# Graph neural network with several message-passing layers over typed, weighted edges

A Trainium2 kernel in raw Bass, and a series of changes to it. Each change is traced through the code, then its result is given.

The kernel sorts the edges by node into rounds, with one gather of up to 128 rows per round, and keeps edges beyond `CAP` in spill windows. In each of seven passes Pool gathers table rows into the eight slots of `G`, DVE folds them into an accumulator, and `acc_done` paces the two together with the SP loads of `slot_idx`. Between passes ACT fills `tile_in`, PE transposes into `ps_T` and multiplies into the five `ps_o` banks, and ACT or DVE reads the banks back; Pool scatters the staged rows to DRAM tables. The loops that stage tiles run in trips of `UN = 5` tiles over two buffer slots. Semaphores counted per tile or per round order the engines, and `Chain` orders DVE's own dependent instructions.

## The inputs

The reference program's inputs, by name, type and shape:

~~~text
x: float32 [3125, 256]
src: int32 [50000]
dst: int32 [50000]
edge_attr_64: float32 [50000, 64]
edge_type_8: int32 [50000]
edge_weight: float32 [50000]
L0_gnn_weight: float32 [8, 256, 256]
L0_gnn_h_bias: float32 [256]
L0_gnn_loop_weight: float32 [256, 256]
L1_gnn_W1_self: float32 [256, 512]
L1_gnn_W1_neigh: float32 [256, 512]
L1_gnn_b1: float32 [512]
L1_gnn_W2_pool: float32 [512, 512]
L1_gnn_b2_pool: float32 [512]
L1_gnn_W2_self: float32 [512, 512]
L1_gnn_W2_neigh: float32 [512, 512]
L1_gnn_b2: float32 [512]
L1_gnn_W3_neigh: float32 [512, 512]
L1_gnn_b3: float32 [512]
L1_gnn_W4_self: float32 [512, 512]
L1_gnn_W4_neigh: float32 [512, 512]
L1_gnn_b4: float32 [512]
L1_gnn_W_fc: float32 [512, 256]
L1_gnn_b_fc: float32 [256]
L2_gnn_weight: float32 [256, 256]
L3_gnn_weight: float32 [320, 256]
L3_gnn_bias: float32 [256]
~~~

## The kernel

This version passes the check below. Parts that the changes do not touch are left out, as marked.

~~~python
from contextlib import ExitStack
import numpy as np
import concourse.bass as bass
from concourse import mybir
F32 = mybir.dt.float32
BF16 = mybir.dt.bfloat16
I32 = mybir.dt.int32
ALU = mybir.AluOpType
ACT = mybir.ActivationFunctionType
P = 128
UN = 5
def build_gnn(nc, x_in, src_in, dst_in, attr_in, type_in, weight_in,
              w0_in, b0_in, loop_in,
              w1s_in, w1n_in, b1_in, wp_in, bp_in, w2s_in, w2n_in, b2_in, w3_in, b3_in,
              w4s_in, w4n_in, b4_in, wfc_in, bfc_in, wl2_in, wl3_in, bl3_in, out):
    N, D = x_in.shape
    (E,) = src_in.shape
    R = w0_in.shape[0]
    HID = w1s_in.shape[1]
    DE = attr_in.shape[1]
    T = 5 * (-(-N // (P * 5)))
    NP = T * P
    TI = T // UN
    CAP = 41
    SPW = 32
    GB = 8
    ROUNDS = 2 * GB * (-(-(CAP + E // P) // (2 * GB)))
    RI = ROUNDS // (2 * GB)
    RC = ROUNDS + CAP
    EP = max(p for p in range(1, P + 1) if E % p == 0)
    EC = E // EP
    HC = 40
    HS = EC // HC
    assert EC % HC == 0 and HS % 2 == 0
    ZROW = NP
    REC = 3 * SPW + 3
    SPILLS = T + -(-E // SPW)
    KD, KH = D // P, HID // P
    EPS = 1e-5
    HALF = float(np.float32(0.5) ** np.float32(0.5))
    SLOTS2 = [u % 2 for u in range(UN)]
    USES = [3, 2]
    with ExitStack() as ctx:
        def sb(name, shape, dt=F32):
            return ctx.enter_context(nc.sbuf_tensor(name, shape, dt))
        def sem(name):
            return ctx.enter_context(nc.semaphore(name))
        def sems(prefix, names):
            return {n: sem(f"{prefix}_{n}") for n in names.split()}
        def dram(name, shape, dt=F32):
            return nc.dram_tensor(name, shape, dt)
# ... lines 52 to 64 left out
        H = sb("H", [P, T, HID])
        G = sb("G", [P, GB, HID])
# ... lines 67 to 119 left out
        ps_T = [ctx.enter_context(nc.psum_tensor(f"ps_T{i}", [P, HID], F32)) for i in range(2)]
        ps_o = [ctx.enter_context(nc.psum_tensor(f"ps_o{i}", [P, HID], F32)) for i in range(5)]
        ps_m = ctx.enter_context(nc.psum_tensor("ps_m", [P, HID], F32))
# ... lines 123 to 154 left out
        def fold_buf(i):
            a = KH * D + i * KH * HID
            return Hflat[:, a:a + KH * HID].rearrange("p (k n) -> p k n", k=KH)
# ... lines 158 to 169 left out
        L = {"t0": sems("t0", f"{made} {sent} kept"), "tm": sems("tm", f"{sent} kept"),
# ... lines 171 to 176 left out
        SPL = [sems(f"spl{n}", "dve load row") for n in range(7)]
# ... lines 178 to 183 left out
        PER_PASS = GB + ROUNDS
        MARKS = 20
        mark = sb("mark", [1, MARKS])
        HOT0 = 3
        SPB_AT, SPB_PER = 2, 13
        EA_AT, EA_PER = 2, 9
        FOLD = [(w4s_in, [(f_wfc, f_F, 0, D)]),
# ... lines 191 to 196 left out
        FOLD_BIAS = {1: ((2, 3), [biasA]), 4: ((0, 1), [biasC, biasB])}
        FOLDED = sum(v.shape[0] // P * len(outs) for v, outs in FOLD) + 3
        class Chain:
            def __init__(self, eng, s):
                self.eng, self.sem, self.base, self.n = eng, s, 0, 0
            def __call__(self, ins):
                ins.then_inc(self.sem, 1)
                self.n += 1
            def sync(self):
                self.eng.wait_ge(self.sem, self.base + self.n)
            def link(self, ins):
                self(ins)
                self.sync()
        def w(eng, s, v):
            if not isinstance(v, int) or v > 0:
                eng.wait_ge(s, v)
        def apart(eng):
            eng.nop(nofuse=True)
        def loop(eng, n, body, chain=None):
            start = chain.n if chain else 0
            body(0)
            per = chain.n - start if chain else 0
            with eng.Fori(1, n) as i:
                if chain:
                    chain.base, chain.n = i * per + start, 0
                body(i)
            if chain:
                chain.base, chain.n = 0, start + n * per
        def lag(u):
            return 1 if u == 0 else 2
        def slot_uses(i, u):
            return i * USES[u % 2] + u // 2
        block = ctx.enter_context(nc.Block())
        @block.sync
        def _(sp):
# ... lines 232 to 256 left out
            def row_numbers(n):
                kind = 1 if n == 0 else 0
                def body(i):
                    for h in range(2):
                        w(sp, acc_done, n * PER_PASS + i * 2 * GB + h * GB)
                        sp.dma_start(slot_idx[:, h, :], idx[:, kind, bass.ds(i * 2 * GB + h * GB, GB)])\
                            .then_inc(rows_in[h], 16)
                loop(sp, RI, body)
            sp.wait_ge(pr["flat"], 1)
            for n in range(7):
# ... lines 267 to 275 left out
        def _(po):
# ... lines 277 to 301 left out
            def windows(i):
                for u in range(UN):
                    if u == 0:
                        w(po, pr["flat"], 0 if isinstance(i, int) else i)
                        po.tensor_copy(pool_at[:, :], win_at[:, bass.ds(i * UN, UN)]).then_inc(pr["at"], 1)
                        po.wait_ge(pr["at"], i + 1)
                    apart(po)
                    po.indirect_dma_start(out=win[:, u, :], out_offset=None, in_=rec_row,
                                          in_offset=bass.IndirectOffsetOnAxis(ap=pool_at[:, u:u + 1], axis=1))\
                        .then_inc(win_in[u], 16)
            loop(po, TI, windows)
            po.wait_ge(pr["flat"], TI)
            with po.Fori(0, T) as t:
                n = po.value_load(small_i[0:1, 1, bass.ds(t, 1)], min_val=0, max_val=SPILLS)
                first = po.value_load(small_i[0:1, 2, bass.ds(t, 1)], min_val=0, max_val=SPILLS)
                with po.If(n):
                    with po.Fori(0, n) as j:
                        q = nc.s_assert_within(po.snap(first + j), 0, SPILLS - 1, skip_runtime_bounds_check_because="the windows counted by this program are below their bound")
                        po.wait_ge(spb["dve"], 1 + SPB_PER * q + SPB_AT)
                        apart(po)
                        po.indirect_dma_start(out=sp_win[:, :], out_offset=None, in_=rec_row,
                                              in_offset=bass.IndirectOffsetOnAxis(ap=sp_at[:, :], axis=1))\
                            .then_inc(spb["window"], 16)
                        po.wait_ge(spb["dve"], 1 + SPB_PER * q + SPB_PER)
                        po.dma_start(spill[bass.ds(q, 1), :, :].rearrange("q p c -> p (q c)"), sp_rec[:, :])\
                            .then_inc(spb["stored"], 16)
                        po.wait_ge(spb["stored"], q * 16 + 16)
            q_total = po.value_load(small_i[0:1, 3, 0:1], min_val=0, max_val=SPILLS)
            def scatter(ph, table, width, **bound):
                S = L[ph]
                def body(i):
                    for u in range(UN):
                        s = u % 2
                        if u == 0:
                            w(po, S["sent0"], 48 * i)
                            w(po, S["sent1"], 32 * i)
                            po.tensor_copy(pool_at[:, :], node_of[:, bass.ds(i * UN, UN)]).then_inc(S["at"], 1)
                            po.wait_ge(S["at"], i + 1)
                        po.wait_ge(S["out"], i * UN + u + 1)
                        apart(po)
                        po.indirect_dma_start(out=table, out_offset=bass.IndirectOffsetOnAxis(ap=pool_at[:, u:u + 1], axis=0),
                                              in_=stage[:, s, 0:width], in_offset=None, **bound).then_inc(S[f"sent{s}"], 16)
                loop(po, TI, body)
                po.wait_ge(S["sent0"], 48 * TI)
                po.wait_ge(S["sent1"], 32 * TI)
            def gathers(n, table, width):
                def body(i):
                    for h in range(2):
                        po.wait_ge(rows_in[h], (n * RI + i + 1) * 16)
                        for u in range(GB):
                            po.wait_ge(acc_done, n * PER_PASS + i * 2 * GB + h * GB + u + 1)
                            apart(po)
                            po.indirect_dma_start(out=G[:, u, 0:width], out_offset=None, in_=table,
                                                  in_offset=bass.IndirectOffsetOnAxis(ap=slot_idx[:, h, u:u + 1], axis=0))\
                                .then_inc(gather_in[u], 16)
                loop(po, RI, body)
                S = SPL[n]
                with po.If(q_total):
                    with po.Fori(0, q_total) as q:
                        po.wait_ge(S["dve"], q * (2 * SPW) + 1)
                        po.dma_start(sp_rec[:, :], spill[bass.ds(q, 1), :, :].rearrange("q p c -> p (q c)"))\
                            .then_inc(S["load"], 16)
                        with po.Fori(0, SPW) as j:
                            po.wait_ge(S["dve"], (q * SPW + j) * 2 + 2)
                            apart(po)
                            po.indirect_dma_start(out=G[:, 0, 0:width], out_offset=None, in_=table,
                                                  in_offset=bass.IndirectOffsetOnAxis(ap=sp_idx[:, :], axis=0))\
                                .then_inc(S["row"], 16)
            S = L["t0"]
            def table0_and_attributes(i):
                for u in range(UN):
                    s = u % 2
                    if u == 0:
                        w(po, S["sent0"], 48 * i)
                        w(po, S["sent1"], 32 * i)
                        w(po, ea["sum"], i * UN)
                        po.tensor_copy(pool_at[:, :], node_of[:, bass.ds(i * UN, UN)]).then_inc(S["at"], 1)
                        po.tensor_copy(pool_at2[:, :], attr_at[:, bass.ds(i * UN, UN)]).then_inc(S["at"], 1)
                        po.wait_ge(S["at"], i * 2 + 2)
                    w(po, ea["sum"], i * UN + u + 1 - lag(u))
                    apart(po)
                    po.indirect_dma_start(out=attr_win[s], out_offset=None, in_=attr_row,
                                          in_offset=bass.IndirectOffsetOnAxis(ap=pool_at2[:, u:u + 1], axis=1))\
                        .then_inc(ea[f"in{s}"], 16)
                    po.wait_ge(S["out"], (i * UN + u + 1) * 4)
                    apart(po)
                    po.indirect_dma_start(out=table0[:, :], out_offset=bass.IndirectOffsetOnAxis(ap=pool_at[:, u:u + 1], axis=0),
                                          in_=stage[:, s, :], in_offset=None).then_inc(S[f"sent{s}"], 16)
            loop(po, TI, table0_and_attributes)
            with po.If(q_total):
                with po.Fori(0, q_total) as q:
                    po.wait_ge(ea["dve"], q * EA_PER + 1)
                    po.dma_start(sp_rec[:, :], spill[bass.ds(q, 1), :, :].rearrange("q p c -> p (q c)"))\
                        .then_inc(ea["load"], 16)
                    po.wait_ge(ea["dve"], q * EA_PER + 1 + EA_AT)
                    apart(po)
                    po.indirect_dma_start(out=sp_attr, out_offset=None, in_=attr_row,
                                          in_offset=bass.IndirectOffsetOnAxis(ap=sp_at[:, :], axis=1))\
                        .then_inc(ea["window"], 16)
            po.wait_ge(S["sent0"], 48 * TI)
            po.wait_ge(S["sent1"], 32 * TI)
            gathers(0, table0[:, :].rearrange("n (r f) -> (n r) f", r=R), D)
            for ph, n, table, width in (("tm", 1, table_h, D), ("thp", 2, table_hp, HID), ("tv", 3, table_y, HID),
# ... lines 405 to 409 left out
        def _(act):
            ch = Chain(act, act_chain)
            def roots(n):
                act.wait_ge(ln_var, n + 1)
                act.activation(std[:, :], std[:, :], ACT.Sqrt).then_inc(ln_std, 1)
            def tile_turned(S, T_, s):
                act.wait_ge(S["turned"], T_ + 1)
                act.activation(tile_T[:, s, :], ps_T[s][:, :], ACT.Copy).then_inc(S["lhs"], 1)
# ... lines 418 to 420 left out
            S = L["t0"]
            act.wait_ge(ln_ready, 1)
            def table0_tiles(i):
                for u in range(UN):
                    T_, s = i * UN + u, u % 2
                    w(act, S["turned"], T_ + 1 - lag(u))
                    apart(act)
                    act.activation(tile_in[:, s, 0:D], x[:, T_, :], ACT.Relu, bias=nmr[:, bass.ds(T_, 1)],
                                   scale=rstd[:, bass.ds(T_, 1)]).then_inc(S["in"], 1)
                    w(act, S["mm"], (T_ + 1 - lag(u)) * 5)
                    act.wait_ge(S["turned"], T_ + 1)
                    act.activation(tile_T[:, s, 0:D], ps_T[s][:, 0:D], ACT.Copy).then_inc(S["lhs"], 1)
                    w(act, S[f"sent{s}"], slot_uses(i, u) * 16)
                    for c in range(4):
                        act.wait_ge(S["mm"], T_ * 5 + c + 1)
                        act.activation(stage[:, s, c * HID:(c + 1) * HID], ps_o[c][:, :], ACT.Copy).then_inc(S["out"], 1)
            loop(act, TI, table0_tiles)
            act.wait_ge(ea["done"], 1)
            act.wait_ge(S["mm"], 5 * T)
            act.wait_ge(ld["zero"], 16 * 7)
# ... lines 441 to 478 left out
            S = L["tm"]
            act.wait_ge(ln_ready, 2)
            def rows_h(i):
                for u in range(UN):
                    T_, s = i * UN + u, u % 2
                    w(act, S[f"sent{s}"], slot_uses(i, u) * 16)
                    apart(act)
                    act.activation(stage[:, s, 0:D], x[:, T_, :], ACT.Relu, bias=nmr[:, bass.ds(T_, 1)],
                                   scale=rstd[:, bass.ds(T_, 1)]).then_inc(S["out"], 1)
                    act.activation(H[:, T_, 0:D], x[:, T_, :], ACT.Relu, bias=nmr[:, bass.ds(T_, 1)],
                                   scale=rstd[:, bass.ds(T_, 1)]).then_inc(S["kept"], 1)
            loop(act, TI, rows_h)
            S = L["thp"]
            act.wait_ge(passed, 2)
            def pool_tiles(i):
                for u in range(UN):
                    T_, s = i * UN + u, u % 2
                    w(act, S["turned"], T_ + 1 - lag(u))
                    apart(act)
                    act.activation(tile_in[:, s, :], H[:, T_, :], ACT.Copy).then_inc(S["in"], 1)
            loop(act, TI, pool_tiles)
            S = L["ty"]
            act.wait_ge(L["thp"]["mm"], T)
            def y_tiles(i):
                for u in range(UN):
                    T_, s = i * UN + u, u % 2
                    w(act, S["turned"], T_ + 1 - lag(u))
                    apart(act)
                    act.activation(tile_in[:, s, :], H[:, T_, :], ACT.Copy).then_inc(S["in"], 1)
                    w(act, S["mm"], T_ + 1 - lag(u))
                    tile_turned(S, T_, s)
                    act.wait_ge(S["mm"], T_ + 1)
                    apart(act)
                    act.activation(H[:, T_, :], ps_o[u][:, :], ACT.Copy).then_inc(S["out"], 1)
            loop(act, TI, y_tiles)
            S = L["tv"]
            act.wait_ge(passed, 3)
            def max_tiles(i):
                for u in range(UN):
                    T_, s = i * UN + u, u % 2
                    w(act, S["turned"], T_ + 1 - lag(u))
                    apart(act)
                    act.activation(tile_in[:, s, :], acc512[:, T_, :], ACT.Copy).then_inc(S["in"], 1)
                    w(act, S[f"sent{s}"], slot_uses(i, u) * 16)
                    act.wait_ge(S["kept"], T_ + 1)
                    apart(act)
                    act.activation(stage[:, s, 0:HID], H[:, T_, :], ACT.Copy).then_inc(S["out"], 1)
            loop(act, TI, max_tiles)
            roots(2)
            S = L["t2"]
            act.wait_ge(ln_ready, 3)
            def table2_tiles(i):
                for u in range(UN):
                    T_, s = i * UN + u, u % 2
                    w(act, S["turned"], T_ + 1 - lag(u))
                    apart(act)
                    act.activation(tile_in[:, s, 0:D], x[:, T_, :], ACT.Relu, bias=nmr[:, bass.ds(T_, 1)],
                                   scale=rstd[:, bass.ds(T_, 1)]).then_inc(S["in"], 1)
                    w(act, S[f"sent{s}"], slot_uses(i, u) * 16)
                    act.wait_ge(S["mm"], T_ + 1)
                    act.activation(stage[:, s, 0:D], ps_o[u][:, 0:D], ACT.Copy).then_inc(S["out"], 1)
            loop(act, TI, table2_tiles)
            roots(3)
            S = L["t3"]
            act.wait_ge(ln_ready, 4)
            def rows3(i):
                for u in range(UN):
                    T_, s = i * UN + u, u % 2
                    w(act, S[f"sent{s}"], slot_uses(i, u) * 16)
                    apart(act)
                    act.activation(stage[:, s, 0:D], x[:, T_, :], ACT.Relu, bias=nmr[:, bass.ds(T_, 1)],
                                   scale=rstd[:, bass.ds(T_, 1)]).then_inc(S["out"], 1)
            loop(act, TI, rows3)
            S = L["ro"]
            act.wait_ge(passed, 7)
            def last_tiles(i):
                for u in range(UN):
                    T_, s = i * UN + u, u % 2
                    w(act, S["turned"], T_ + 1 - lag(u))
                    apart(act)
                    act.activation(tile_in[:, s, 0:D], acc256[:, T_, :], ACT.Copy).then_inc(S["in"], 1)
                    act.activation(tile_in[:, s, D:D + DE], attr_sum[:, T_, :], ACT.Copy).then_inc(S["in"], 1)
            loop(act, TI, last_tiles)
        @block.tensor
        def _(pe):
            pe.wait_ge(pr["const"], 8)
            def histogram(a):
                def body(i):
                    for s in range(2):
                        pe.wait_ge(pr["hot"], HOT0 + a * 2 * HS + i * 4 + s * 2 + 2)
                        for c in range(HC):
                            first = isinstance(i, int) and s == 0 and c == 0
                            mm = pe.matmul(ps_o[a][0:T, 0:P], hi_hot[:, s, c, :], lo_hot[:, s, c, :],
                                           start=first, stop=c == HC - 1, skip_group_check=True)
                        mm.then_inc(pr["hist"], 1)
                loop(pe, HS // 2, body)
# ... lines 575 to 582 left out
            def turn(S, T_, s, widths, lhs_per, n_in=1):
                pe.wait_ge(S["in"], (T_ + 1) * n_in)
                for k, width in enumerate(widths):
                    mm = pe.transpose(ps_T[s][0:width, k * P:(k + 1) * P], tile_in[:, s, k * P:k * P + width], ident[:, :])
                mm.then_inc(S["turned"], 1)
                pe.wait_ge(S["lhs"], (T_ + 1) * lhs_per)
            S = L["t0"]
# ... lines 590 to 637 left out
                    def add(a, right, width, first, last=False):
                        for k in range(KH):
                            mm = pe.matmul(ps_m[:, 0:width], f_bias[:, a, k, :], right[:, k, 0:width],
                                           start=first and k == 0, stop=last and k == KH - 1, skip_group_check=True)
                        return mm
                    def add_row(r, width):
                        return pe.matmul(ps_m[:, 0:width], ones_row[:, :], f_row[0:1, r, 0:width],
                                         start=False, stop=True, skip_group_check=True)
# ... lines 646 to 659 left out
            def product(ph, widths, weights, wide, lhs_per=1, n_in=1, row=None, free="out"):
                S = L[ph]
                def body(i):
                    for u in range(UN):
                        T_, s = i * UN + u, u % 2
                        w(pe, S["lhs"], (T_ + 1 - lag(u)) * lhs_per)
                        turn(S, T_, s, widths, lhs_per, n_in)
                        w(pe, S[free], T_ + 1 - UN)
                        for k, width in enumerate(widths):
                            mm = pe.matmul(ps_o[u][:, 0:wide], tile_T[0:width, s, k * P:(k + 1) * P], weights[0:width, k, :],
                                           start=k == 0, stop=row is None and k == len(widths) - 1)
                        if row is not None:
                            mm = pe.matmul(ps_o[u][:, 0:wide], ones_row[:, :], row, start=False, stop=True)
                        mm.then_inc(S["mm"], 1)
                loop(pe, TI, body)
                pe.wait_ge(S[free], T)
            pe.wait_ge(fo["out"], out_n)
            product("thp", [P] * KH, w_hp, HID)
            product("ty", [P] * KH, w_y, HID, row=biasC[0:1, :])
            product("tv", [P] * KH, w_v, HID, free="kept")
            pe.wait_ge(ld["l2"], 16)
            product("t2", [P] * KD, wl2, D)
# ... lines 682 to 684 left out
        def _(ve):
            ch = Chain(ve, dve_chain)
            marks = (mark[:, k:k + 1] for k in range(MARKS))
            bc = lambda a, n: a.unsqueeze(2).to_broadcast([a.shape[0], a.shape[1], n])
            ve.wait_ge(pr["const"], 8)
# ... lines 690 to 709 left out
            for a in range(2):
                def hot(i):
                    for s in range(2):
                        w(ve, pr["hist"], a * HS + i * 2 + s - 1 if a else (i * 2 + s - 1))
                        at = bass.ds((i * 2 + s) * HC, HC)
                        ve.tensor_tensor(lo_hot[:, s, :, :], bc(edge_b[:, 2 * a, at], P),
                                         iota_b[0:EP, :].unsqueeze(1).to_broadcast([EP, HC, P]), ALU.is_equal)\
                            .then_inc(pr["hot"], 1)
                        ve.tensor_tensor(hi_hot[:, s, :, :], bc(edge_b[:, 2 * a + 1, at], T),
                                         iota_b[0:EP, 0:T].unsqueeze(1).to_broadcast([EP, HC, T]), ALU.is_equal)\
                            .then_inc(pr["hot"], 1)
                loop(ve, HS // 2, hot)
            ve.wait_ge(pr["hist"], 2 * HS)
            ch(ve.tensor_copy(hist[:, 0, :], ps_o[0][0:T, 0:P]))
# ... lines 724 to 728 left out
            ve.tensor_copy(tot[:, 0:1], hist[:, 2, P - 1:P]).then_inc(pr["sums"], 1)
            ch(ve.tensor_scalar(sp_f[0:T, 0:1], part_f[0:T, :], -float(P), 4095.0, ALU.mult, ALU.add))
            ch.link(ve.tensor_tensor(hist[:, 3, :], hist[:, 2, :], hist[:, 0, :], ALU.subtract))
            ch.link(ve.scalar_tensor_tensor(out=hist[:, 7, :], in0=hist[:, 5, :], scalar=sp_f[0:T, 0:1],
# ... lines 733 to 782 left out
            ve.wait_ge(pr["norm"], 2)
            ch(ve.reciprocal(norm_in[:, :], normtmp[:, 0, :]))
            ch.link(ve.reciprocal(norm_out[:, :], normtmp[:, 1, :]))
            def flatten(i):
                for u in range(UN):
                    t = i * UN + u
                    apart(ve)
                    off = ve.value_load(small_i[0:1, 0, bass.ds(t, 1)], min_val=0, max_val=ROUNDS)
                    at = bass.ds(off, CAP)
                    ve.wait_ge(win_in[u], (i + 1) * 16)
                    rec = win[:, u, :].rearrange("p (j c) -> p j c", c=3)
                    recf = win[:, u, :].bitcast(F32).rearrange("p (j c) -> p j c", c=3)
                    ch.link(ve.tensor_scalar(mask[:, 0, :], iota_f[:, 0:CAP], degf[:, bass.ds(t, 1)], None, ALU.is_lt))
                    ch(ve.scalar_tensor_tensor(out=tmpw[:, 0, :], in0=rec[:, :, 0], scalar=-float(ZROW),
                                               in1=mask[:, 0, :], op0=ALU.add, op1=ALU.mult))
                    ch(ve.scalar_tensor_tensor(out=tmpw[:, 1, :], in0=rec[:, :, 1], scalar=-float(ZROW * R),
                                               in1=mask[:, 0, :], op0=ALU.add, op1=ALU.mult))
                    ch(ve.tensor_tensor(wt[:, at], recf[:, :, 2], mask[:, 0, :], ALU.mult))
                    ch.sync()
                    ch(ve.tensor_scalar(idx[:, 0, at], tmpw[:, 0, :], float(ZROW), None, ALU.add))
                    ch(ve.tensor_scalar(idx[:, 1, at], tmpw[:, 1, :], float(ZROW * R), None, ALU.add))
                    ch(ve.tensor_copy(round_tile[0:1, at], sp_tile[0:1, bass.ds(t, 1)].to_broadcast([1, CAP])))
                    ch.sync()
                ve.memset(mask[:, 1, :], 0.0).then_inc(pr["flat"], 1)
            loop(ve, TI, flatten, ch)
            ve.memset(next(marks), 0.0).then_inc(spb["dve"], 1)
            t_start = ch.n
            with ve.Fori(0, T) as t:
                ch.base, ch.n = t * 2 + t_start, 0
                ch(ve.tensor_scalar(sp_run[:, 0:1], startf[:, bass.ds(t, 1)], float(CAP), None, ALU.add))
                ch.link(ve.tensor_scalar(sp_run[:, 1:2], degf[:, bass.ds(t, 1)], -float(CAP), None, ALU.add))
                n = ve.value_load(small_i[0:1, 1, bass.ds(t, 1)], min_val=0, max_val=SPILLS)
                first = ve.value_load(small_i[0:1, 2, bass.ds(t, 1)], min_val=0, max_val=SPILLS)
                with ve.If(n):
                    with ve.Fori(0, n) as j:
                        q = nc.s_assert_within(ve.snap(first + j), 0, SPILLS - 1, skip_runtime_bounds_check_because="the windows counted by this program are below their bound")
                        sc = Chain(ve, spb["dve"])
                        sc.base = q * SPB_PER + 1
                        sc.link(ve.tensor_scalar(sp_f[:, 2:3], sp_run[:, 0:1], float(E), None, ALU.min))
                        sc(ve.tensor_scalar(sp_at[:, :], sp_f[:, 2:3], 3.0, None, ALU.mult))
                        assert sc.n == SPB_AT
                        sc.link(ve.tensor_scalar(sp_m[:, 0, :], iota_f[:, 0:SPW], sp_run[:, 1:2], None, ALU.is_lt))
                        ve.wait_ge(spb["window"], q * 16 + 16)
                        rec = sp_win[:, :].rearrange("p (j c) -> p j c", c=3)
                        recf = sp_win[:, :].bitcast(F32).rearrange("p (j c) -> p j c", c=3)
# ... lines 828 to 833 left out
                        sc(ve.tensor_copy(sp_rec[:, 3 * SPW:3 * SPW + 1], sp_tile[:, bass.ds(t, 1)]))
                        sc(ve.tensor_copy(sp_rec[:, 3 * SPW + 1:3 * SPW + 2], sp_f[:, 2:3]))
                        sc.link(ve.tensor_copy(sp_rec[:, 3 * SPW + 2:3 * SPW + 3], sp_run[:, 1:2]))
                        sc(ve.tensor_scalar(sp_run[:, 0:1], sp_run[:, 0:1], float(SPW), None, ALU.add))
# ... lines 838 to 841 left out
            def layer_norm(n):
                def sums(i):
                    for u in range(UN):
                        ch(ve.bn_stats(stats[:, i * UN + u, :], x[:, i * UN + u, :]))
                loop(ve, TI, sums, ch)
                ch.sync()
                for t in range(T):
                    ch(ve.bn_aggr(mv[:, t, :], stats[:, t, :]))
                ch.sync()
                ve.tensor_scalar(std[:, :], mv[:, :, 1], EPS, None, ALU.add).then_inc(ln_var, 1)
                ve.wait_ge(ln_std, n + 1)
                ch.link(ve.reciprocal(rstd[:, :], std[:, :]))
                if n == 3:
                    ch.link(ve.tensor_tensor(rstd[:, :], rstd[:, :], norm_out[:, :], ALU.mult))
                ve.scalar_tensor_tensor(out=nmr[:, :], in0=mv[:, :, 0], scalar=-1.0, in1=rstd[:, :],
                                        op0=ALU.mult, op1=ALU.mult).then_inc(ln_ready, 1)
            def tile_turned(S, T_, s, wide, last=None, mm_lag=None):
                w(ve, S["mm"], mm_lag)
                ve.wait_ge(S["turned"], T_ + 1)
                ve.tensor_copy(tile_T[:, s, 0:wide], ps_T[s][:, 0:wide]).then_inc(S["lhs"], 1)
                if last:
                    ve.tensor_copy(tile_T[0:last, s, wide:wide + P], ps_T[s][0:last, wide:wide + P]).then_inc(S["lhs"], 1)
            def rounds(n, wide, kind):
# ... lines 865 to 868 left out
                def fold_in(t, row, weight):
                    if kind == "weighted":
                        return ve.scalar_tensor_tensor(out=view[:, t, :], in0=row, scalar=weight, in1=view[:, t, :],
                                                       op0=ALU.mult, op1=ALU.add)
                    return ve.tensor_tensor(view[:, t, :], view[:, t, :], row, ALU.max if kind == "max" else ALU.add)
                def body(i):
                    for h in range(2):
                        first = i * 2 * GB + h * GB
                        _, tiles = nc.values_load_multi_w_load_instructions(
                            round_tile[0:1, bass.ds(first, GB)], engines=[ve.engine], min_val=0, max_val=T - 1,
                            skip_runtime_bounds_check_because="the numbers of tiles, written by this program")
                        for u in range(GB):
                            ve.wait_ge(gather_in[u], (n * 2 * RI + i * 2 + h + 1) * 16)
                            ve.wait_ge(acc_done, n * PER_PASS + GB + first + u)
                            fold_in(tiles[u], G[:, u, 0:wide], wt[:, bass.ds(first + u, 1)]).then_inc(acc_done, 1)
                loop(ve, RI, body)
                ve.wait_ge(acc_done, (n + 1) * PER_PASS)
                S = SPL[n]
                ve.memset(next(marks), 0.0).then_inc(S["dve"], 1)
                with ve.If(q_total):
                    with ve.Fori(0, q_total) as q:
                        ve.wait_ge(S["load"], q * 16 + 16)
                        apart(ve)
                        t = ve.value_load(sp_rec[0:1, 3 * SPW:3 * SPW + 1], min_val=0, max_val=T - 1)
                        at = SPW if n == 0 else 0
                        with ve.Fori(0, SPW) as j:
                            m = q * SPW + j
                            ve.wait_ge(S["dve"], m * 2 + 1)
                            ve.tensor_copy(sp_idx[:, :], sp_rec[:, bass.ds(j + at, 1)]).then_inc(S["dve"], 1)
                            ve.wait_ge(S["row"], m * 16 + 16)
                            fold_in(t, G[:, 0, 0:wide], sp_rec[:, bass.ds(j + 2 * SPW, 1)].bitcast(F32))\
                                .then_inc(S["dve"], 1)
                            ve.wait_ge(S["dve"], m * 2 + 3)
            ve.wait_ge(pr["x"], 16 * T)
            layer_norm(0)
            S = L["t0"]
            def attributes(i):
                for u in range(UN):
# ... lines 907 to 909 left out
                    ch.link(ve.scalar_tensor_tensor(out=mask[:, 1, :], in0=iota_f[:, 0:CAP], scalar=attr_hi[:, at],
                                                    in1=mask[:, 0, :], op0=ALU.is_lt, op1=ALU.mult))
                    ve.wait_ge(ea[f"in{s}"], (slot_uses(i, u) + 1) * 16)
                    av = attr_win[s].rearrange("p (j f) -> p j f", f=DE)
                    ch.link(ve.tensor_tensor(av, av, bc(mask[:, 1:2, :].rearrange("p a j -> p (a j)"), DE), ALU.mult))
                    ve.tensor_reduce(attr_sum[:, T_, :], attr_win[s].rearrange("p (j f) -> p f j", f=DE),
                                     mybir.AxisListType.X, ALU.add).then_inc(ea["sum"], 1)
                    ve.wait_ge(S["mm"], T_ * 5 + 5)
                    ve.scalar_tensor_tensor(out=x[:, T_, :], in0=ps_o[4][:, 0:D], scalar=HALF, in1=x[:, T_, :],
                                            op0=ALU.mult, op1=ALU.add).then_inc(S["kept"], 1)
            loop(ve, TI, attributes, ch)
            ve.wait_ge(S["kept"], T)
            ch(ve.tensor_tensor(x[:, :, :], x[:, :, :], biasA[:, 0:D].unsqueeze(1).to_broadcast([P, T, D]), ALU.add))
            ve.wait_ge(ea["sum"], T)
            ve.memset(next(marks), 0.0).then_inc(ea["dve"], 1)
            with ve.If(q_total):
                with ve.Fori(0, q_total) as q:
                    sc = Chain(ve, ea["dve"])
                    sc.base = q * EA_PER + 1
                    ve.wait_ge(ea["load"], q * 16 + 16)
                    apart(ve)
                    t = ve.value_load(sp_rec[0:1, 3 * SPW:3 * SPW + 1], min_val=0, max_val=T - 1)
                    sc.link(ve.tensor_scalar(sp_f[:, 2:3], sp_rec[:, 3 * SPW + 1:3 * SPW + 2], float(E - SPW), None, ALU.min))
                    sc(ve.tensor_scalar(sp_at[:, :], sp_f[:, 2:3], float(DE), None, ALU.mult))
                    assert sc.n == EA_AT
                    sc.link(ve.tensor_tensor(sp_f[:, 3:4], sp_rec[:, 3 * SPW + 1:3 * SPW + 2], sp_f[:, 2:3], ALU.subtract))
                    sc(ve.tensor_tensor(sp_f[:, 0:1], sp_f[:, 3:4], sp_rec[:, 3 * SPW + 2:3 * SPW + 3], ALU.add))
                    sc.link(ve.tensor_scalar(sp_m[:, 0, :], iota_f[:, 0:SPW], sp_f[:, 3:4], None, ALU.is_ge))
                    sc.link(ve.scalar_tensor_tensor(out=sp_m[:, 1, :], in0=iota_f[:, 0:SPW], scalar=sp_f[:, 0:1],
                                                    in1=sp_m[:, 0, :], op0=ALU.is_lt, op1=ALU.mult))
                    ve.wait_ge(ea["window"], q * 16 + 16)
                    av = sp_attr.rearrange("p (j f) -> p j f", f=DE)
                    sc.link(ve.tensor_tensor(av, av, bc(sp_m[:, 1:2, :].rearrange("p a j -> p (a j)"), DE), ALU.mult))
# ... lines 943 to 946 left out
            ch.sync()
            ve.memset(next(marks), 0.0).then_inc(ea["done"], 1)
            rounds(0, D, "sum")
            x2 = x[:, :, :].rearrange("p t f -> p (t f)")
            acc2 = acc[:, 0:T * D]
            ch(ve.scalar_tensor_tensor(out=x2, in0=acc2, scalar=HALF, in1=x2, op0=ALU.mult, op1=ALU.add))
            ch.sync()
            ve.memset(next(marks), 0.0).then_inc(passed, 1)
            ve.wait_ge(fo["out"], FOLDED)
            layer_norm(1)
# ... lines 957 to 959 left out
            S = L["thp"]
            def pool_rows(i):
                for u in range(UN):
                    T_, s = i * UN + u, u % 2
                    tile_turned(S, T_, s, HID, mm_lag=T_ + 1 - lag(u))
                    w(ve, S[f"sent{s}"], slot_uses(i, u) * 16)
                    ve.wait_ge(S["mm"], T_ + 1)
                    ch.link(ve.tensor_tensor(stage[:, s, 0:HID], ps_o[u][:, :], biasB[:, :], ALU.add))
                    ve.tensor_scalar(stage[:, s, 0:HID], stage[:, s, 0:HID], 0.0, None, ALU.max).then_inc(S["out"], 1)
            ve.wait_ge(passed, 2)
            loop(ve, TI, pool_rows, ch)
            rounds(2, HID, "max")
            ve.memset(next(marks), 0.0).then_inc(passed, 1)
            S = L["tv"]
            ve.wait_ge(L["ty"]["out"], T)
            def y_rows(i):
                for u in range(UN):
                    T_, s = i * UN + u, u % 2
                    tile_turned(S, T_, s, HID, mm_lag=T_ + 1 - lag(u))
                    ve.wait_ge(S["mm"], T_ + 1)
                    ve.tensor_tensor(H[:, T_, :], ps_o[u][:, :], H[:, T_, :], ALU.add).then_inc(S["kept"], 1)
            loop(ve, TI, y_rows, ch)
            ve.wait_ge(S["in"], T)
            rounds(3, HID, "sum")
            ve.wait_ge(S["out"], T)
            ch.link(ve.tensor_tensor(Hflat, Hflat, acc[:, :], ALU.add))
            S = L["tg"]
            def g_rows(i):
                for u in range(UN):
                    T_, s = i * UN + u, u % 2
                    w(ve, S[f"sent{s}"], slot_uses(i, u) * 16)
                    ve.scalar_tensor_tensor(out=stage[:, s, 0:D], in0=H[:, T_, D:2 * D], scalar=rdeg1[:, bass.ds(T_, 1)],
                                            in1=biasA[:, D:2 * D], op0=ALU.mult, op1=ALU.add).then_inc(S["out"], 1)
# ... lines 993 to 995 left out
            ch.link(ve.tensor_tensor(x[:, :, :], x[:, :, :], biasA[:, 0:D].unsqueeze(1).to_broadcast([P, T, D]), ALU.add))
            ve.memset(next(marks), 0.0).then_inc(passed, 1)
            rounds(4, D, "sum")
            ch.link(ve.tensor_tensor(acc256, acc256, bc(rdeg[:, :], D), ALU.mult))
            ch.link(ve.tensor_tensor(x2, x2, acc2, ALU.add))
            ve.memset(next(marks), 0.0).then_inc(passed, 1)
            layer_norm(2)
            S = L["t2"]
            def turned2(i):
                for u in range(UN):
                    T_, s = i * UN + u, u % 2
                    tile_turned(S, T_, s, D, mm_lag=T_ + 1 - lag(u))
            loop(ve, TI, turned2, ch)
            rounds(5, D, "weighted")
            ch.link(ve.scalar_tensor_tensor(out=x2, in0=acc2, scalar=0.0, in1=x2, op0=ALU.max, op1=ALU.add))
            ve.memset(next(marks), 0.0).then_inc(passed, 1)
            layer_norm(3)
            rounds(6, D, "sum")
            ve.memset(next(marks), 0.0).then_inc(passed, 1)
            S = L["ro"]
            ve.wait_ge(ld["l3"], 48)
            def last_rows(i):
                for u in range(UN):
                    T_, s = i * UN + u, u % 2
                    tile_turned(S, T_, s, D, last=DE, mm_lag=T_ + 1 - lag(u))
                    w(ve, S[f"sent{s}"], slot_uses(i, u) * 16)
                    ve.wait_ge(S["mm"], T_ + 1)
                    ch.link(ve.scalar_tensor_tensor(out=stage[:, s, 0:D], in0=ps_o[u][:, 0:D], scalar=norm_in[:, bass.ds(T_, 1)],
                                                    in1=biasC[:, 0:D], op0=ALU.mult, op1=ALU.add))
                    ve.scalar_tensor_tensor(out=stage[:, s, 0:D], in0=stage[:, s, 0:D], scalar=0.0, in1=x[:, T_, :],
                                            op0=ALU.max, op1=ALU.add).then_inc(S["out"], 1)
            loop(ve, TI, last_rows, ch)
_INS = ['x', 'src', 'dst', 'edge_attr_64', 'edge_type_8', 'edge_weight',
# ... lines 1029 to 1033 left out
def kernel(**inputs):
# ... lines 1035 to 1039 left out
    for name in _INS:
        a = np.ascontiguousarray(inputs[name])
        arrays[f"in_{name}_dram"] = a
        args.append(nc.dram_tensor(f"in_{name}_dram", a.shape, _mybir.dt.from_np(a.dtype), kind="ExternalInput").ap())
    args.append(nc.dram_tensor("out_0_dram", arrays["in_x_dram"].shape, F32, kind="ExternalOutput").ap())
# ... lines 1045 to 1048 left out
~~~

## The check

Each version is built for the chip and then run in the instruction-level simulator with its race detector on. The run must end, and the outputs must be finite and agree with the reference within bounds. A version can fail by a data race (a PSUM bank conflict among them), a semaphore race, a deadlock, NaN or inf, wrong values, a read of memory that it has not written, or a refusal by the build. The simulator fills memory that was never written with NaN and refuses most reads of bytes that still belong to an earlier tile.

## Change 1, to the kernel above

~~~diff
--- before.py
+++ after.py
@@ -845,8 +845,10 @@
                         ch(ve.bn_stats(stats[:, i * UN + u, :], x[:, i * UN + u, :]))
                 loop(ve, TI, sums, ch)
                 ch.sync()
-                for t in range(T):
-                    ch(ve.bn_aggr(mv[:, t, :], stats[:, t, :]))
+                def moments(i):
+                    for u in range(UN):
+                        ch(ve.bn_aggr(mv[:, i * UN + u, :], stats[:, i * UN + u, :]))
+                loop(ve, TI, moments, ch)
                 ch.sync()
                 ve.tensor_scalar(std[:, :], mv[:, :, 1], EPS, None, ALU.add).then_inc(ln_var, 1)
                 ve.wait_ge(ln_std, n + 1)
@@ -884,11 +886,10 @@
                 loop(ve, RI, body)
                 ve.wait_ge(acc_done, (n + 1) * PER_PASS)
                 S = SPL[n]
-                ve.memset(next(marks), 0.0).then_inc(S["dve"], 1)
+                ve.memset(sp_f[:, 1:2], 0.0).then_inc(S["dve"], 1)
                 with ve.If(q_total):
                     with ve.Fori(0, q_total) as q:
                         ve.wait_ge(S["load"], q * 16 + 16)
-                        apart(ve)
                         t = ve.value_load(sp_rec[0:1, 3 * SPW:3 * SPW + 1], min_val=0, max_val=T - 1)
                         at = SPW if n == 0 else 0
                         with ve.Fori(0, SPW) as j:
@@ -921,13 +922,12 @@
             ve.wait_ge(S["kept"], T)
             ch(ve.tensor_tensor(x[:, :, :], x[:, :, :], biasA[:, 0:D].unsqueeze(1).to_broadcast([P, T, D]), ALU.add))
             ve.wait_ge(ea["sum"], T)
-            ve.memset(next(marks), 0.0).then_inc(ea["dve"], 1)
+            ve.memset(sp_f[:, 1:2], 0.0).then_inc(ea["dve"], 1)
             with ve.If(q_total):
                 with ve.Fori(0, q_total) as q:
                     sc = Chain(ve, ea["dve"])
                     sc.base = q * EA_PER + 1
                     ve.wait_ge(ea["load"], q * 16 + 16)
-                    apart(ve)
                     t = ve.value_load(sp_rec[0:1, 3 * SPW:3 * SPW + 1], min_val=0, max_val=T - 1)
                     sc.link(ve.tensor_scalar(sp_f[:, 2:3], sp_rec[:, 3 * SPW + 1:3 * SPW + 2], float(E - SPW), None, ALU.min))
                     sc(ve.tensor_scalar(sp_at[:, :], sp_f[:, 2:3], float(DE), None, ALU.mult))
~~~

The change turns the unrolled `bn_aggr` loop into a run-time loop, points the `S["dve"]` and `ea["dve"]` starting memsets at `sp_f[:, 1:2]` instead of fresh `mark` columns, and drops `apart(ve)` before two `value_load` calls. Two things are to be checked: whether every memset of `sp_f[:, 1:2]` is ordered against other accesses of that column, and whether each `value_load` reads `sp_rec` only after its load has landed.

`rounds` closes its folds with `ve.wait_ge(acc_done, (n + 1) * PER_PASS)`, and each of the `ROUNDS` folds is a DVE instruction that adds 1 to `acc_done`. The `S["dve"]` memset follows that wait. The `ea["dve"]` memset follows `ve.wait_ge(ea["sum"], T)`, counted by DVE's own reductions. The Trainium skill (PSUM — Partial Sum Buffer) states that VectorE's queue is strict FIFO, so DVE accesses of `sp_f[:, 1:2]` issued ahead of the counted instructions have finished before each memset. Each memset still adds 1, so `m * 2 + 1` and `q * EA_PER + 1` are reached.

Each load of `sp_rec` adds 16 to its semaphore, and DVE waits for `q * 16 + 16` before the `value_load` in the same stream. In `rounds` the next load waits for `(q + 1) * 64 + 1` on `S["dve"]`, after both increments of all 32 rows, so one load is in flight. The dropped nop counted nothing.

The `bn_aggr` loop makes 5 chained calls in each of `TI` trips, `T` in all, which `ch.sync()` awaits.

Verdict: it passes the check.

Result: the version passed the check.

## Change 2, on top of change 1

~~~diff
--- before.py
+++ after.py
@@ -786,7 +786,6 @@
             def flatten(i):
                 for u in range(UN):
                     t = i * UN + u
-                    apart(ve)
                     off = ve.value_load(small_i[0:1, 0, bass.ds(t, 1)], min_val=0, max_val=ROUNDS)
                     at = bass.ds(off, CAP)
                     ve.wait_ge(win_in[u], (i + 1) * 16)
@@ -886,7 +885,7 @@
                 loop(ve, RI, body)
                 ve.wait_ge(acc_done, (n + 1) * PER_PASS)
                 S = SPL[n]
-                ve.memset(sp_f[:, 1:2], 0.0).then_inc(S["dve"], 1)
+                ve.memset(next(marks), 0.0).then_inc(S["dve"], 1)
                 with ve.If(q_total):
                     with ve.Fori(0, q_total) as q:
                         ve.wait_ge(S["load"], q * 16 + 16)
@@ -922,7 +921,7 @@
             ve.wait_ge(S["kept"], T)
             ch(ve.tensor_tensor(x[:, :, :], x[:, :, :], biasA[:, 0:D].unsqueeze(1).to_broadcast([P, T, D]), ALU.add))
             ve.wait_ge(ea["sum"], T)
-            ve.memset(sp_f[:, 1:2], 0.0).then_inc(ea["dve"], 1)
+            ve.memset(next(marks), 0.0).then_inc(ea["dve"], 1)
             with ve.If(q_total):
                 with ve.Fori(0, q_total) as q:
                     sc = Chain(ve, ea["dve"])
~~~

The change removes `apart(ve)` before the `value_load` in `flatten` and returns the starting memsets of `S["dve"]` and `ea["dve"]` to fresh columns of `mark`. Two things are to be checked: whether the `value_load` of `small_i` can directly follow the run-time wait that ends the previous tile, and whether all the `next(marks)` calls together fit in the `MARKS` columns.

`flatten` writes `mask`, `tmpw`, `wt`, `idx` and `round_tile`; its `value_load` reads row 0 of `small_i`. For `u` from 1 to 4 the line ahead of that load is the previous tile's `ch.sync()`, a wait on `self.base + self.n` with base `i * per + start`. The nop of `apart` touches no memory and raises no semaphore, so wait and load keep their order on DVE. The spill loop holds the same pair: `ch.base, ch.n = t * 2 + t_start, 0` makes its last `ch.link` a run-time wait, and `n = ve.value_load(small_i[0:1, 1, bass.ds(t, 1)], min_val=0, max_val=SPILLS)` follows with nothing between. The build takes this form.

`marks` yields `MARKS = 20` columns. The restored lines draw one column for `ea["dve"]` and one for each of the seven passes in `SPL`, eight in all. They now read as in the kernel above, whose draws fit the 20. Each memset therefore has its own column, and each still adds the 1 that `q * EA_PER + 1` and `m * 2 + 1` count.

Verdict: it passes the check.

Result: the version passed the check.

## Change 3, to the kernel above

~~~diff
--- before.py
+++ after.py
@@ -494,7 +494,6 @@
                 for u in range(UN):
                     T_, s = i * UN + u, u % 2
                     w(act, S["turned"], T_ + 1 - lag(u))
-                    apart(act)
                     act.activation(tile_in[:, s, :], H[:, T_, :], ACT.Copy).then_inc(S["in"], 1)
             loop(act, TI, pool_tiles)
             S = L["ty"]
@@ -503,7 +502,6 @@
                 for u in range(UN):
                     T_, s = i * UN + u, u % 2
                     w(act, S["turned"], T_ + 1 - lag(u))
-                    apart(act)
                     act.activation(tile_in[:, s, :], H[:, T_, :], ACT.Copy).then_inc(S["in"], 1)
                     w(act, S["mm"], T_ + 1 - lag(u))
                     tile_turned(S, T_, s)
~~~

The change removes `apart(act)` between the wait on `S["turned"]` and the copy of `H[:, T_, :]` into `tile_in`, in `pool_tiles` and `y_tiles`. Two things are to be checked: whether that activation can carry a run-time wait value together with the run-time offset of `H`, and whether `tile_in[:, s, :]` is rewritten only after the transposes that read it have finished.

`w(act, S["turned"], T_ + 1 - lag(u))` is a wait in ACT's own stream, and the activation behind it reads `H[:, T_, :]`. From the second trip on, `T_` is a run-time value in both. A queued engine instruction starts only when its semaphore is ready, and the nop between the two carried no count and no operand. `y_rows` already pairs them: `ve.wait_ge(S["mm"], T_ + 1)` stands directly before a `tensor_tensor` that reads and writes `H[:, T_, :]`. The kernel above builds with that pair on DVE, so the activation can follow its wait directly as well.

`turn` increments `S["turned"]` on the last transpose of a tile, and PE's matmuls complete in program order, so a count of k covers tiles 0 to k-1. Slots alternate 0, 1, 0, 1, 0. At `u = 0` the previous user of slot 0 is tile `T_ - 1`, and lag 1 waits for `T_`. At `u` of 1 to 4 the wait is `T_ - 1`, covering tiles through `T_ - 2`; the previous user is `T_ - 3` at `u = 1` and `T_ - 2` otherwise. `y_tiles` starts after `act.wait_ge(L["thp"]["mm"], T)`, so all `thp` transposes precede it.

Verdict: it passes the check.

Result: the version passed the check.

## Change 4, to the kernel above

~~~diff
--- before.py
+++ after.py
@@ -318,7 +318,6 @@
                     with po.Fori(0, n) as j:
                         q = nc.s_assert_within(po.snap(first + j), 0, SPILLS - 1, skip_runtime_bounds_check_because="the windows counted by this program are below their bound")
                         po.wait_ge(spb["dve"], 1 + SPB_PER * q + SPB_AT)
-                        apart(po)
                         po.indirect_dma_start(out=sp_win[:, :], out_offset=None, in_=rec_row,
                                               in_offset=bass.IndirectOffsetOnAxis(ap=sp_at[:, :], axis=1))\
                             .then_inc(spb["window"], 16)
@@ -338,7 +337,6 @@
                             po.tensor_copy(pool_at[:, :], node_of[:, bass.ds(i * UN, UN)]).then_inc(S["at"], 1)
                             po.wait_ge(S["at"], i + 1)
                         po.wait_ge(S["out"], i * UN + u + 1)
-                        apart(po)
                         po.indirect_dma_start(out=table, out_offset=bass.IndirectOffsetOnAxis(ap=pool_at[:, u:u + 1], axis=0),
                                               in_=stage[:, s, 0:width], in_offset=None, **bound).then_inc(S[f"sent{s}"], 16)
                 loop(po, TI, body)
@@ -350,7 +348,6 @@
                         po.wait_ge(rows_in[h], (n * RI + i + 1) * 16)
                         for u in range(GB):
                             po.wait_ge(acc_done, n * PER_PASS + i * 2 * GB + h * GB + u + 1)
-                            apart(po)
                             po.indirect_dma_start(out=G[:, u, 0:width], out_offset=None, in_=table,
                                                   in_offset=bass.IndirectOffsetOnAxis(ap=slot_idx[:, h, u:u + 1], axis=0))\
                                 .then_inc(gather_in[u], 16)
@@ -363,7 +360,6 @@
                             .then_inc(S["load"], 16)
                         with po.Fori(0, SPW) as j:
                             po.wait_ge(S["dve"], (q * SPW + j) * 2 + 2)
-                            apart(po)
                             po.indirect_dma_start(out=G[:, 0, 0:width], out_offset=None, in_=table,
                                                   in_offset=bass.IndirectOffsetOnAxis(ap=sp_idx[:, :], axis=0))\
                                 .then_inc(S["row"], 16)
~~~

The change removes `apart(po)` between a semaphore wait and the indirect DMA behind it, in the spill-window loop, in `scatter`, and in both loops of `gathers`. Two things are to be checked: whether each indirect DMA can directly follow a wait on a run-time value, and whether the DMAs in `gathers` read `slot_idx` and `sp_idx` and overwrite `G` only after the awaited counts are reached.

The offsets `sp_at[:, :]`, `pool_at[:, u:u + 1]`, `slot_idx[:, h, u:u + 1]` and `sp_idx[:, :]` have fixed addresses; only the wait values are run-time. The Trainium skill (DMA: Bandwidth & Descriptors) states that a semaphore wait happens on the issuing sequencer before dispatch. `po.wait_ge(spb["dve"], 1 + SPB_PER * q + SPB_PER)` already stands directly before a `dma_start` with a run-time offset. The nop ordered nothing, so each indirect DMA still follows its wait.

In `gathers`, `rows_in[h]` receives 16 per pass trip and Pool waits for `(n * RI + i + 1) * 16`, so `slot_idx` has landed. Write `first` for `i * 2 * GB + h * GB`. Fold k runs after `acc_done` is `n * PER_PASS + GB + k` and adds 1. From the ninth round of a pass on, Pool's wait for `n * PER_PASS + first + u + 1` therefore means fold `first - 8 + u` is done, the last reader of `G[:, u]`. The first eight rounds wait for the `GB` increments that open a pass, which the diff does not touch.

In the spill loop, for row m, the memset gives 1, earlier rows 2m, and the copy into `sp_idx` 1. The wait for `2m + 2` covers that copy and the previous fold's read of `G[:, 0]`.

Verdict: it passes the check.

Result: the version passed the check.

## Change 5, on top of change 2

~~~diff
--- before.py
+++ after.py
@@ -672,7 +672,6 @@
                             mm = pe.matmul(ps_o[u][:, 0:wide], ones_row[:, :], row, start=False, stop=True)
                         mm.then_inc(S["mm"], 1)
                 loop(pe, TI, body)
-                pe.wait_ge(S[free], T)
             pe.wait_ge(fo["out"], out_n)
             product("thp", [P] * KH, w_hp, HID)
             product("ty", [P] * KH, w_y, HID, row=biasC[0:1, :])
@@ -889,6 +888,7 @@
                 with ve.If(q_total):
                     with ve.Fori(0, q_total) as q:
                         ve.wait_ge(S["load"], q * 16 + 16)
+                        apart(ve)
                         t = ve.value_load(sp_rec[0:1, 3 * SPW:3 * SPW + 1], min_val=0, max_val=T - 1)
                         at = SPW if n == 0 else 0
                         with ve.Fori(0, SPW) as j:
@@ -927,6 +927,7 @@
                     sc = Chain(ve, ea["dve"])
                     sc.base = q * EA_PER + 1
                     ve.wait_ge(ea["load"], q * 16 + 16)
+                    apart(ve)
                     t = ve.value_load(sp_rec[0:1, 3 * SPW:3 * SPW + 1], min_val=0, max_val=T - 1)
                     sc.link(ve.tensor_scalar(sp_f[:, 2:3], sp_rec[:, 3 * SPW + 1:3 * SPW + 2], float(E - SPW), None, ALU.min))
                     sc(ve.tensor_scalar(sp_at[:, :], sp_f[:, 2:3], float(DE), None, ALU.mult))
~~~

The change removes the closing `pe.wait_ge(S[free], T)` from `product` and puts `apart(ve)` back before the two `value_load` calls on `sp_rec`. Two things are to be checked: whether `pool_rows` has read the last five `ps_o` tiles of `thp` before the first matmuls of `ty` overwrite them, and whether the first matmuls of `tv` follow the reads of `ps_o` in `y_tiles`.

For tile `T_` of `thp`, `pool_rows` copies `ps_T` into `tile_T` and raises `S["lhs"]`, waits for a `sent` count and for `S["mm"]`, then reads `ps_o[u]`. Before its matmul for tile T-1, PE waits in `turn` for `lhs` at T. That covers DVE through the copy, and so the reads of `ps_o[0]` to `ps_o[3]`. The read of `ps_o[4]` comes after that matmul.

`ty` has its own `S`, and `w(pe, S[free], T_ + 1 - UN)` evaluates to -4 through 0 for its first five tiles, so `w` emits nothing. The inputs and `lhs` of `ty` come from ACT, which starts on `act.wait_ge(L["thp"]["mm"], T)`, a count by PE. No edge leads from DVE's read to the `ty` matmul into `ps_o[4]`. The Trainium skill (PSUM — Partial Sum Buffer) makes a PE write with a DVE read of one bank and quadrant a collision.

For `tv`, `lhs` comes from `y_rows` after `ve.wait_ge(L["ty"]["out"], T)`, which counts ACT's reads, so that place is ordered. The restored nops order nothing. The `ps_o[4]` write and read race.

Verdict: it fails with a data race.

Result: the version failed with a data race.

~~~text
PsumBankConflict: PSUM bank conflict (core 0): PE WRITE(ps_o4) and the earlier DVE READ(ps_o4) both use PSUM bank 6, partitions 0-31, and nothing orders them: the earlier instruction is DVE instruction #1555 and engine PE is only synchronized with DVE instructions through #1554. Two engines may not access one 2048-byte PSUM bank within the same 32-partition quadrant at the same time, reads included and whether or not their bytes overlap (here partitions 0-127 on DVE and 0-127 on PE): the bank is one single-ported RAM per partition and the hardware does not arbitrate. On trn2 the NEFF runs to completion and NRT reports TRAINIUM_NC_ERROR_TYPE_PSUM_COLLISION (NRT_EXEC_COMPLETED_WITH_ERR, code 1004), a colliding read can return corrupted data and a colliding Activation or DVE write is mostly dropped; measured for every pairing of a PE write, an Activation read or write and a DVE read or write in one block, clean across quadrants and across banks. Order the two with a semaphore wait, or put them on different banks. (neuron-cc's scheduler fences such pairs, in a pass concourse does not run; Tile serializes the accesses to each PSUM bank.)
[cut]
~~~

## Change 6, to the kernel above

~~~diff
--- before.py
+++ after.py
@@ -363,7 +363,6 @@
                             .then_inc(S["load"], 16)
                         with po.Fori(0, SPW) as j:
                             po.wait_ge(S["dve"], (q * SPW + j) * 2 + 2)
-                            apart(po)
                             po.indirect_dma_start(out=G[:, 0, 0:width], out_offset=None, in_=table,
                                                   in_offset=bass.IndirectOffsetOnAxis(ap=sp_idx[:, :], axis=0))\
                                 .then_inc(S["row"], 16)
@@ -379,12 +378,10 @@
                         po.tensor_copy(pool_at2[:, :], attr_at[:, bass.ds(i * UN, UN)]).then_inc(S["at"], 1)
                         po.wait_ge(S["at"], i * 2 + 2)
                     w(po, ea["sum"], i * UN + u + 1 - lag(u))
-                    apart(po)
                     po.indirect_dma_start(out=attr_win[s], out_offset=None, in_=attr_row,
                                           in_offset=bass.IndirectOffsetOnAxis(ap=pool_at2[:, u:u + 1], axis=1))\
                         .then_inc(ea[f"in{s}"], 16)
                     po.wait_ge(S["out"], (i * UN + u + 1) * 4)
-                    apart(po)
                     po.indirect_dma_start(out=table0[:, :], out_offset=bass.IndirectOffsetOnAxis(ap=pool_at[:, u:u + 1], axis=0),
                                           in_=stage[:, s, :], in_offset=None).then_inc(S[f"sent{s}"], 16)
             loop(po, TI, table0_and_attributes)
@@ -394,7 +391,6 @@
                     po.dma_start(sp_rec[:, :], spill[bass.ds(q, 1), :, :].rearrange("q p c -> p (q c)"))\
                         .then_inc(ea["load"], 16)
                     po.wait_ge(ea["dve"], q * EA_PER + 1 + EA_AT)
-                    apart(po)
                     po.indirect_dma_start(out=sp_attr, out_offset=None, in_=attr_row,
                                           in_offset=bass.IndirectOffsetOnAxis(ap=sp_at[:, :], axis=1))\
                         .then_inc(ea["window"], 16)
@@ -424,7 +420,6 @@
                 for u in range(UN):
                     T_, s = i * UN + u, u % 2
                     w(act, S["turned"], T_ + 1 - lag(u))
-                    apart(act)
                     act.activation(tile_in[:, s, 0:D], x[:, T_, :], ACT.Relu, bias=nmr[:, bass.ds(T_, 1)],
                                    scale=rstd[:, bass.ds(T_, 1)]).then_inc(S["in"], 1)
                     w(act, S["mm"], (T_ + 1 - lag(u)) * 5)
~~~

The change removes `apart` before the spill gathers' indirect DMA, before three indirect DMAs of the `t0` phase, and before the Relu activation in `table0_tiles`. Two things are to be checked: whether that activation can carry a run-time wait together with run-time offsets for `x`, `nmr` and `rstd`, and whether the DMAs in `table0_and_attributes` start only after their waits on `ea["sum"]` and `S["out"]`.

The activation takes `x[:, T_, :]`, `nmr[:, bass.ds(T_, 1)]` and `rstd[:, bass.ds(T_, 1)]`, behind a wait for `T_ + 1 - lag(u)` on `S["turned"]`. DVE's folds already combine these: `ve.wait_ge(acc_done, n * PER_PASS + GB + first + u)` stands directly before `fold_in`, whose weighted form has run-time offsets in `view` and in the scalar `wt`. Engine instructions start when their semaphore is ready, so the nop added no order. `act.wait_ge(ln_ready, 1)` makes `nmr` and `rstd` ready, and DVE first rewrites `x[:, T_, :]` after its wait for `T_ * 5 + 5` on `S["mm"]`, after the tile was transposed.

In `table0_and_attributes` the waits stay in Pool's stream ahead of the DMAs, and a DMA's wait is done on the issuing sequencer. At `u = 0` the count on `ea["sum"]` is `T_`, covering tile `T_ - 1`, the last user of slot 0. Otherwise it is `T_ - 1`, covering the slot's last user at `T_ - 2` or earlier. ACT makes four `S["out"]` increments per tile, so `(i * UN + u + 1) * 4` means all four parts of `stage` are written. The spill waits `q * EA_PER + 1 + EA_AT` and `(q * SPW + j) * 2 + 2` likewise precede their DMAs.

Verdict: it passes the check.

Result: the version passed the check.

## Change 7, on top of change 1

~~~diff
--- before.py
+++ after.py
@@ -805,7 +805,7 @@
                     ch.sync()
                 ve.memset(mask[:, 1, :], 0.0).then_inc(pr["flat"], 1)
             loop(ve, TI, flatten, ch)
-            ve.memset(next(marks), 0.0).then_inc(spb["dve"], 1)
+            ve.memset(sp_f[:, 1:2], 0.0).then_inc(spb["dve"], 1)
             t_start = ch.n
             with ve.Fori(0, T) as t:
                 ch.base, ch.n = t * 2 + t_start, 0
@@ -922,12 +922,13 @@
             ve.wait_ge(S["kept"], T)
             ch(ve.tensor_tensor(x[:, :, :], x[:, :, :], biasA[:, 0:D].unsqueeze(1).to_broadcast([P, T, D]), ALU.add))
             ve.wait_ge(ea["sum"], T)
-            ve.memset(sp_f[:, 1:2], 0.0).then_inc(ea["dve"], 1)
+            ve.memset(next(marks), 0.0).then_inc(ea["dve"], 1)
             with ve.If(q_total):
                 with ve.Fori(0, q_total) as q:
                     sc = Chain(ve, ea["dve"])
                     sc.base = q * EA_PER + 1
                     ve.wait_ge(ea["load"], q * 16 + 16)
+                    apart(ve)
                     t = ve.value_load(sp_rec[0:1, 3 * SPW:3 * SPW + 1], min_val=0, max_val=T - 1)
                     sc.link(ve.tensor_scalar(sp_f[:, 2:3], sp_rec[:, 3 * SPW + 1:3 * SPW + 2], float(E - SPW), None, ALU.min))
                     sc(ve.tensor_scalar(sp_at[:, :], sp_f[:, 2:3], float(DE), None, ALU.mult))
~~~

The change points the starting memset of `spb["dve"]` at `sp_f[:, 1:2]`, returns that of `ea["dve"]` to a `mark` column, and restores `apart(ve)` before the attribute spill's `value_load`. Two things are to be checked: whether the `spb["dve"]` memset is ordered against every other access of `sp_f[:, 1:2]`, and whether the `value_load` in `rounds`, still without `apart(ve)`, reads `sp_rec` only after `S["load"]`.

`flatten` ends each tile with `ch.sync()`, so DVE work through the last tile's counted instructions is done when the `spb["dve"]` memset is issued. Behind it, the loop over `t` issues two chained `tensor_scalar` instructions and waits in `ch.link` for `t * 2 + t_start + 2`. DVE's queue is strict FIFO, so that wait at `t = 0` stands behind the memset too. The later memsets of `sp_f[:, 1:2]`, in `rounds`, each follow `ve.wait_ge(acc_done, (n + 1) * PER_PASS)`, counted by `ROUNDS` DVE folds. Apart from these memsets, the printed lines use columns 0, 2 and 3 of `sp_f`. The memset still adds 1, the base in `q * SPB_PER + 1`.

In `rounds`, Pool's load of `sp_rec` adds 16 to `S["load"]`, and DVE waits for `q * 16 + 16` ahead of the `value_load` in one stream. The following load waits for `(q + 1) * (2 * SPW) + 1` on `S["dve"]`: 1 from the memset and 64 per window, so no second load can fill the count. The record read is the landed one. `ea["dve"]` gets 1 from its `mark` memset, as `sc.base` expects.

Verdict: it passes the check.

Result: the version passed the check.
